# A change to a kernel

A Trainium2 kernel in raw Bass. Each change is traced through the code before it is run; then its result is given, and at the end why.

## The kernel

This version passes the check below. Parts that the changes do not touch are left out, as marked.

~~~python
from contextlib import ExitStack
import concourse.bass as bass
from concourse import mybir
F32 = mybir.dt.float32
# ... lines 5 to 10 stand in the diff
HEADS = 16
HD = D // HEADS
QUADS = 4
GROUPS = HEADS // QUADS
SLOT = 32
ONES = 3 * HD
EXPERTS = 8
EPS = 1e-5
def need(engine, semaphore, count):
    if not isinstance(count, int) or count > 0:
        engine.wait_ge(semaphore, count)
# ... lines 22 to 45 stand in the diff
                        sp.dma_start(X[:], t["x"].rearrange("b p d -> p b d")).then_inc(loaded, 16)
                        sp.wait_ge(loaded, 16)
                    @block.gpsimd
                    def _(pool):
                        nc.gpsimd.memset(QB[:].bitcast(F32), 0.0)
# ... lines 51 to 59 stand in the diff
                half = inner.enter_context(nc.sbuf_tensor(f"half_{tag}", [P, 3, B], F32))
                stats_done = inner.enter_context(nc.semaphore(f"stats_done_{tag}"))
                aggr_done = inner.enter_context(nc.semaphore(f"aggr_done_{tag}"))
                eps_done = inner.enter_context(nc.semaphore(f"eps_done_{tag}"))
                with nc.Block() as block:
                    @block.vector
                    def _(dve):
                        with dve.Fori(0, B) as b:
                            nc.vector.bn_stats(stats[:, b, :], X[:, b, :]).then_inc(stats_done, 1)
                        dve.wait_ge(stats_done, B)
                        V = nc.vector
# ... lines 71 to 82 left out
                    def _(pool):
                        pool.wait_ge(aggr_done, 6)
                        nc.gpsimd.tensor_scalar(rstd[:], rstd[:], 1.0, EPS, ALU.mult,
                                                ALU.add).then_inc(eps_done, 1)
                        pool.wait_ge(eps_done, 1)
                        nc.gpsimd.tensor_tensor(rstd[:], rstd[:], minus_half[:], ALU.pow)
        def attention(layer):
            tag = f"L{layer}"
            scale = (1.0 / D ** 0.5) if layer == 0 else HD ** -0.5
            with ExitStack() as inner:
                def isb(name, shape, dtype=F32):
                    return inner.enter_context(nc.sbuf_tensor(f"{name}_{tag}", shape, dtype))
                def sem(name):
                    return inner.enter_context(nc.semaphore(f"{name}_{tag}"))
# ... lines 97 to 107 left out
                XN = isb("XN", [P, 2, D])
# ... lines 109 to 118 left out
                NM = isb("NM", [P, 2, GROUPS, P])
                MX = isb("MX", [P, 2, HEADS])
                E = isb("E", [P, GROUPS, QUADS, P])
                OS = isb("OS", [P, 2, GROUPS, P])
# ... lines 123 to 125 left out
                bank_t, bank_q, bank_k, bank_o = banks[0], banks[1], banks[2], banks[7]
                bank_s, bank_st = banks[3:5], banks[5:7]
                params_in = sem("params_in")
# ... lines 129 to 132 left out
                xn_ready, xb_ready = sem("xn_ready"), sem("xb_ready")
                t_done, xct_ready = sem("t_done"), sem("xct_ready")
# ... lines 135 to 142 left out
                out_done, x_done = sem("out_done"), sem("x_done")
                N_PARAMS = 10
                def pipeline(engine, step):
                    for n in range(-2, 4):
                        step(n, n % 4)
                    with engine.Fori(0, (B - 8) // 4) as j:
                        for r in range(4):
                            step(4 * j + 4 + r, r)
                    for n in range(B - 4, B + 3):
                        step(n, n % 4)
                def exists(n, ahead):
                    return not isinstance(n, int) or 0 <= n + ahead < B
# ... lines 155 to 158 left out
                with nc.Block() as block:
# ... lines 160 to 172 left out
                        def step(n, r):
                            p, q = r % 2, 1 - r % 2
                            if exists(n, 1):
                                sp.wait_ge(k_ready, n + 2)
                                spread(KB, KS[:, (r + 1) % 4, :, :], q, kb_in)
                            if exists(n, -1):
                                sp.wait_ge(qa_ready, n)
                                spread(QB, QA[:, q, :, :], q, qb_in)
                            if exists(n, 2) and exists(n, 4):
                                sp.wait_ge(t_done, n + 3)
                                sp.dma_start(C[:, p, :], t["ctx"][n + 4]).then_inc(ctx_in[p], 16)
# ... lines 184 to 305 left out
                    def _(act):
# ... lines 307 to 313 left out
                        def step(n, r):
                            p, q = r % 2, 1 - r % 2
                            if exists(n, 1):
                                for bank, Z, b, done, ready, used in ((bank_k, ZK, bk, k_done, zk_ready, k_ready),
# ... lines 318 to 320 left out
                                    for g in range(GROUPS):
                                        ins = nc.scalar.activation(Z[:, q, g, :], bank[:, P * g:P * g + P], ACT.Identity,
                                                                   bias=b[:, g:g + 1])
# ... lines 324 to 345 left out
                    def _(dve):
# ... lines 347 to 352 left out
                        def step(n, r):
# ... lines 354 to 396 left out
                            if mid:
# ... lines 398 to 401 left out
                                nc.vector.tensor_scalar(high.bitcast(F32R), maxima, -1.0, None, ALU.mult).then_inc(nh_ready, 1)
                                dve.wait_ge(nh_ready, n + 1)
                                nc.vector.scalar_tensor_tensor(NM[:, p, :, ONES + 1:P:SLOT].bitcast(F32R), maxima, -1.0,
                                                               high, ALU.mult, ALU.subtract).then_inc(nm_ready, 1)
                            if exists(n, -3):
                                dve.wait_ge(out_done, n - 2)
                                dve.wait_ge(xb_ready, n - 2)
                                nc.vector.tensor_tensor(X[:, n - 3, :], bank_t[:, 0:P], XB[:, q, :],
                                                        ALU.add).then_inc(x_done, 1)
                        pipeline(dve, step)
# ... lines 412 to 424 stand in the diff
                T2 = isb("T2", [P, B, EXPERTS])
                T3 = isb("T3", [P, B, EXPERTS])
                R1 = isb("R1", [P, B])
# ... lines 428 to 438 stand in the diff
                    with engine.Fori(0, (NCH - 2) // 2) as j:
                        for u in range(2):
                            chunk(2 * j + 2 + u, u)
                with nc.Block() as block:
                    @block.sync
# ... lines 444 to 453 stand in the diff
                        def chunk(c, u):
                            pe.wait_ge(xn_ready, 4 * c + 4)
                            need(pe, xt_ready, c - 1)
                            for k in range(4):
                                mm = nc.tensor.transpose(bank_t[u][:, P * k:P * k + P], XN[:, u, k, :], ident[:])
                            mm.then_inc(t_done, 1)
                        chunks(pe, chunk)
                        pe.wait_ge(xt_ready, NCH)
                        for b in range(B):
# ... lines 463 to 468 stand in the diff
                            act.wait_ge(t_done, c + 1)
                            nc.scalar.activation(XT[:, bass.ds(4 * c, 4), :], bank_t[u][:].rearrange("p (k c) -> p k c", k=4),
                                                 ACT.Copy).then_inc(xt_ready, 1)
# ... lines 472 to 497 stand in the diff
                            then(V.tensor_tensor(T1[:], logits, gate_b[:].unsqueeze(1).to_broadcast([P, B, EXPERTS]), ALU.add))
                        else:
                            then(V.tensor_copy(T1[:], logits))
                        then(V.tensor_reduce(R1[:], T1[:], AX_X, ALU.max))
                        V.tensor_tensor(LG[:], T1[:], wide(R1), ALU.subtract).then_inc(exp_in, 1)
# ... lines 503 to 510 left out
                        then(V.scalar_tensor_tensor(T2[:], T3[:], 1.0, T2[:], ALU.is_equal, ALU.mult))
                        then(V.scalar_tensor_tensor(PR[:], T2[:], -2.0, T1[:], ALU.mult, ALU.add))
                        then(V.tensor_reduce(V2[:], PR[:], AX_X, ALU.max))
                        then(V.tensor_tensor(LG[:], PR[:], wide(V2), ALU.is_equal))
# ... lines 515 to 668 stand in the diff
                with nc.Block() as block:
                    @block.sync
                    def _(sp):
                        sp.dma_start(t["out"].rearrange("b p d -> p b d"), X[:]).then_inc(stored, 16)
                        sp.wait_ge(stored, 16)
        load_constants()
        for layer in range(2):
            layer_norm_stats(f"A{layer}")
            attention(layer)
# ... lines 678 to 683 stand in the diff
    a = {k: np.asarray(v) for k, v in inputs.items()}
    out = {"x": a["x"], "ctx": a["ctx_1024"]}
    def heads_out(w):
        v = np.zeros((D, GROUPS, QUADS, SLOT), w.dtype)
        for part in range(3):
# ... lines 689 to 692 left out
        for part in range(3):
# ... lines 694 to 712 left out
    out["L0_gateT"] = a["L0_ffn_gate_w"].T
    out["L1_gateT"] = a["L1_ffn_wg"].T
    out["L0_gateB"] = np.broadcast_to(a["L0_ffn_gate_b"], (P, EXPERTS))
# ... lines 716 to 723 stand in the diff
            full[:F] = dT
# ... lines 725 to 732 stand in the diff
    import concourse.bacc as _bacc
    from concourse import mybir as _mybir
    from concourse.bass_utils import run_bass_kernel_spmd as _run
# ... lines 736 to 740 left out
    shape = inputs["x"].shape
# ... lines 742 to 745 left out
~~~

## The check

Each version is built for the chip and then run in the instruction-level simulator with its race detector on. The run must end, and the outputs must be finite and agree with the reference within bounds. A version can fail by a data race, a semaphore race, a deadlock, NaN or inf, wrong values, a read of memory that it has not written, or a refusal by the build. The simulator fills memory that was never written with NaN and refuses most reads of bytes that still belong to an earlier tile. The race detector takes semaphore waits and drains, with what follows from them, as order. Queue order serves between TensorE's matmuls and transposes, except in the row-tile case below; on another engine it does not order a compute instruction's write after an earlier compute instruction's read, whatever the distance. It also counts as data races, when nothing orders them, two engines on one PSUM bank and 32-partition quadrant, reads included; two matmuls from different row tiles of one tiling mode into one bank and quadrant; and two Pool instructions in which different Q7 cores both read or both write the same 16 partitions, the cores being counted from each operand's start partition. A wait on an engine's compute instruction covers its earlier compute instructions. Most reads of SBUF or PSUM bytes last written under another tensor's name are refused, padding included.

## Change 1, to the kernel above

~~~diff
--- before.py
+++ after.py
@@ -5,6 +5,8 @@
 F32R = mybir.dt.float32r
 ALU = mybir.AluOpType
 ACT = mybir.ActivationFunctionType
+BF16 = mybir.dt.bfloat16
+I32 = mybir.dt.int32
 AX_X = mybir.AxisListType.X
 P = 128
 D = 128
@@ -22,24 +24,36 @@
 def build_program(nc, t):
     B = t["x"].shape[0]
     NCH = B // 4
-    CH = 4 * P
+    TOKENS = B * P
+    SUBTILES = 2 * B + EXPERTS
+    TRASH = 2 * TOKENS
+    ROUND = float(3 * 2 ** 22)
     with ExitStack() as ctx:
         def sb(name, shape):
             return ctx.enter_context(nc.sbuf_tensor(name, shape, F32))
         banks = [ctx.enter_context(nc.psum_tensor(f"bank{i}", [P, 512], F32)) for i in range(8)]
         X = sb("X", [P, B, D])
-        XT = sb("XT", [D, B, P])
-        comb = sb("comb", [P, B, EXPERTS])
+        weight = sb("weight", [P, 2, B])
         ident = sb("ident", [P, P])
         mean = sb("mean", [P, B])
         rstd = sb("rstd", [P, B])
         minus_half = sb("minus_half", [P, B])
+        earlier = sb("earlier", [P, P])
+        ones = sb("ones", [P, P])
+        count = sb("count", [P, P])
+        count_p = sb("count_p", [P, 1])
+        index = ctx.enter_context(nc.sbuf_tensor("index", [P, 2, SUBTILES], I32))
+        expert_of = ctx.enter_context(nc.sbuf_tensor("expert_of", [P, SUBTILES], I32))
+        xn_rows = nc.dram_tensor("xn_rows", [TOKENS, D], F32, kind="Internal").ap()
+        results = nc.dram_tensor("results", [TRASH + SUBTILES * P, D], F32, kind="Internal").ap()
         QB = ctx.enter_context(nc.sbuf_tensor("QB", [P, 2, GROUPS, QUADS, P], F32R))
         KB = ctx.enter_context(nc.sbuf_tensor("KB", [P, 2, GROUPS, QUADS, P], F32R))
         def load_constants():
             with ExitStack() as sems:
                 loaded = sems.enter_context(nc.semaphore("loaded_const"))
                 zeroed = sems.enter_context(nc.semaphore("ident_zeroed"))
+                count_i = sems.enter_context(nc.sbuf_tensor("count_i", [P, P], I32))
+                count_pi = sems.enter_context(nc.sbuf_tensor("count_pi", [P, 1], I32))
                 with nc.Block() as block:
                     @block.sync
                     def _(sp):
@@ -51,9 +65,16 @@
                         nc.gpsimd.memset(KB[:].bitcast(F32), 0.0)
                         nc.gpsimd.memset(minus_half[:], -0.5)
                         nc.gpsimd.memset(ident[:], 0.0).then_inc(zeroed, 1)
-                        pool.wait_ge(zeroed, 1)
+                        nc.gpsimd.memset(ones[:], 1.0).then_inc(zeroed, 1)
+                        nc.gpsimd.iota(count_i[:], [[1, P]], base=0, channel_multiplier=0).then_inc(zeroed, 1)
+                        nc.gpsimd.iota(count_pi[:], [[1, 1]], base=1, channel_multiplier=1).then_inc(zeroed, 1)
+                        pool.wait_ge(zeroed, 4)
                         nc.gpsimd.affine_select(out=ident[:], in_=ident[:], compare_op=ALU.not_equal, fill=1.0,
                                                 base=0, pattern=[[-1, P]], channel_multiplier=1)
+                        nc.gpsimd.affine_select(out=earlier[:], in_=ones[:], compare_op=ALU.is_gt, fill=0.0,
+                                                base=0, pattern=[[1, P]], channel_multiplier=-1)
+                        nc.gpsimd.tensor_copy(count[:], count_i[:])
+                        nc.gpsimd.tensor_copy(count_p[:], count_pi[:])
         def layer_norm_stats(tag):
             with ExitStack() as inner:
                 stats = inner.enter_context(nc.sbuf_tensor(f"stats_{tag}", [P, B, 6], F32))
@@ -412,13 +433,14 @@
         def route(layer):
             tag = f"R{layer}"
             with ExitStack() as inner:
-                def isb(name, shape):
-                    return inner.enter_context(nc.sbuf_tensor(f"{name}_{tag}", shape, F32))
+                def isb(name, shape, dtype=F32):
+                    return inner.enter_context(nc.sbuf_tensor(f"{name}_{tag}", shape, dtype))
                 def sem(name):
                     return inner.enter_context(nc.semaphore(f"{name}_{tag}"))
                 gate = isb("gate", [D, EXPERTS])
                 gate_b = isb("gate_b", [P, EXPERTS])
                 XN = isb("XN", [P, 2, 4, D])
+                XT = isb("XT", [D, B, P])
                 LG = isb("LG", [P, B, EXPERTS])
                 PR = isb("PR", [P, B, EXPERTS])
                 T1 = isb("T1", [P, B, EXPERTS])
@@ -428,11 +450,33 @@
                 V1 = isb("V1", [P, B])
                 V2 = isb("V2", [P, B])
                 KEEP = isb("KEEP", [P, B, EXPERTS])
-                bank_t, bank_l = banks[0:2], banks[2]
+                KEEPB = isb("KEEPB", [P, EXPERTS, B])
+                TOT = isb("TOT", [P, EXPERTS, B])
+                BEFORE = isb("BEFORE", [P, EXPERTS, B])
+                OVER = isb("OVER", [P, EXPERTS, B])
+                EDGE = isb("EDGE", [P, B])
+                tiles_of = isb("tiles_of", [P, EXPERTS])
+                tiles_to = isb("tiles_to", [P, EXPERTS])
+                SLOT_OF = isb("SLOT_OF", [P, 2 * B])
+                HI = isb("HI", [P, 2 * B])
+                LO = isb("LO", [P, 2 * B])
+                AT_LO = isb("AT_LO", [P, 2 * B, P], BF16)
+                AT_HI = isb("AT_HI", [P, 2 * B, SUBTILES], BF16)
+                WHO = isb("WHO", [P, 2 * B, 2, SUBTILES], BF16)
+                IDS = isb("IDS", [P, 2, SUBTILES])
+                UNUSED = isb("UNUSED", [P, SUBTILES])
+                ROW = isb("ROW", [P, 2, SUBTILES])
+                PASTEND = isb("PASTEND", [P, SUBTILES])
+                PAST = isb("PAST", [P, SUBTILES, EXPERTS - 1])
+                bank_t, bank_l, bank_r, bank_n, bank_i = banks[0:2], banks[2], banks[3], banks[4], banks[5]
                 params_in = sem("params_in")
                 xn_ready, t_done, xt_ready = sem("xn_ready"), sem("t_done"), sem("xt_ready")
                 lg_done, chain, exp_in, exp_out = sem("lg_done"), sem("chain"), sem("exp_in"), sem("exp_out")
-                keep_ready = sem("keep_ready")
+                keep_ready, picked, counted, placed = sem("keep_ready"), sem("picked"), sem("counted"), sem("placed")
+                rows_out = [sem("rows_out0"), sem("rows_out1")]
+                past_part = sem("past_part")
+                lo_ready, hi_ready, who_ready, ids_done = (sem("lo_ready"), sem("hi_ready"),
+                                                                     sem("who_ready"), sem("ids_done"))
                 def chunks(engine, chunk):
                     for c in range(2):
                         chunk(c, c)
@@ -444,10 +488,27 @@
                     def _(sp):
                         sp.dma_start(gate[:], t[f"L{layer}_gateT"]).then_inc(params_in, 16)
                         sp.dma_start(gate_b[:], t["L0_gateB"]).then_inc(params_in, 16)
+                        rows = xn_rows.rearrange("(b p) d -> p b d", p=P)
+                        def chunk(c, u):
+                            sp.wait_ge(xn_ready, 4 * c + 4)
+                            sp.dma_start(rows[:, bass.ds(4 * c, 4), :], XN[:, u, :, :]).then_inc(rows_out[u], 16)
+                        chunks(sp, chunk)
+                        for u in range(2):
+                            sp.wait_ge(rows_out[u], 16 * NCH // 2)
                     @block.gpsimd
                     def _(pool):
                         nc.gpsimd.memset(KEEP[:, :, 1:EXPERTS], 1.0)
                         nc.gpsimd.memset(KEEP[:, :, 0:1], 0.0).then_inc(keep_ready, 1)
+                        nc.gpsimd.memset(KEEPB[:, :, 1:B], 1.0)
+                        nc.gpsimd.memset(KEEPB[:, :, 0:1], 0.0)
+                        nc.gpsimd.tensor_scalar(PASTEND[:], count[:, 0:SUBTILES], float(P), float(TRASH), ALU.mult,
+                                                ALU.add).then_inc(past_part, 1)
+                        pool.wait_ge(past_part, 1)
+                        nc.gpsimd.tensor_tensor(PASTEND[:], PASTEND[:], count_p[:].to_broadcast([P, SUBTILES]), ALU.add)
+                        nc.gpsimd.tensor_scalar(EDGE[:], count[:, 0:B], float(P), None, ALU.mult).then_inc(keep_ready, 1)
+                        pool.wait_ge(hi_ready, 1)
+                        nc.gpsimd.tensor_tensor(WHO[:, :, 1, :], AT_HI[:],
+                                                count[:, 0:2 * B].unsqueeze(2).to_broadcast([P, 2 * B, SUBTILES]), ALU.mult).then_inc(who_ready, 1)
                     @block.tensor
                     def _(pe):
                         pe.wait_ge(params_in, 32)
@@ -463,6 +524,16 @@
                             mm = nc.tensor.matmul(bank_l[:, EXPERTS * b:EXPERTS * b + EXPERTS], XT[:, b, :], gate[:],
                                                   start=True, stop=True)
                         mm.then_inc(lg_done, 1)
+                        pe.wait_ge(picked, 1)
+                        chosen = T2[:].rearrange("p b e -> p (b e)")
+                        nc.tensor.matmul(bank_r[:, 0:B * EXPERTS], earlier[:], chosen, start=True, stop=True)
+                        nc.tensor.matmul(bank_n[:, 0:B * EXPERTS], ones[:], chosen, start=True, stop=True).then_inc(counted, 1)
+                        pe.wait_ge(lo_ready, 2)
+                        pe.wait_ge(who_ready, 2)
+                        for k in range(2 * B):
+                            mm = nc.tensor.matmul(bank_i[:, 0:2 * SUBTILES], AT_LO[:, k, :], WHO[:, k, :, :],
+                                                  start=(k == 0), stop=(k == 2 * B - 1))
+                        mm.then_inc(ids_done, 1)
                     @block.scalar
                     def _(act):
                         def chunk(c, u):
@@ -472,26 +543,30 @@
                         chunks(act, chunk)
                         act.wait_ge(exp_in, 1)
                         nc.scalar.activation(PR[:], LG[:], ACT.Exp).then_inc(exp_out, 1)
+                        act.wait_ge(hi_ready, 1)
+                        nc.scalar.activation(WHO[:, :, 0, :], AT_HI[:], ACT.Copy, scale=count_p[:]).then_inc(who_ready, 1)
                     @block.vector
                     def _(dve):
                         def chunk(c, u):
                             need(dve, t_done, c - 1)
+                            if not isinstance(c, int) or c >= 2:
+                                dve.wait_ge(rows_out[u], (c - u) * 8)
                             for k in range(4):
                                 nc.vector.tensor_scalar(XN[:, u, k, :], X[:, 4 * c + k, :],
                                                         mean[:, bass.ds(4 * c + k, 1)],
                                                         rstd[:, bass.ds(4 * c + k, 1)], ALU.subtract,
                                                         ALU.mult).then_inc(xn_ready, 1)
                         chunks(dve, chunk)
-                        count = [0]
+                        chained = [0]
                         def then(ins):
-                            count[0] += 1
+                            chained[0] += 1
                             ins.then_inc(chain, 1)
-                            dve.wait_ge(chain, count[0])
+                            dve.wait_ge(chain, chained[0])
                         V = nc.vector
                         def wide(a):
                             return a[:].unsqueeze(2).to_broadcast([P, B, EXPERTS])
                         dve.wait_ge(params_in, 32)
-                        dve.wait_ge(keep_ready, 1)
+                        dve.wait_ge(keep_ready, 2)
                         dve.wait_ge(lg_done, 1)
                         logits = bank_l[:, 0:B * EXPERTS].rearrange("p (b e) -> p b e", e=EXPERTS)
                         if layer == 0:
@@ -515,154 +590,270 @@
                         then(V.tensor_tensor_scan(T3[:].rearrange("p b e -> p (b e)"), KEEP[:].rearrange("p b e -> p (b e)"),
                                                   LG[:].rearrange("p b e -> p (b e)"), 0.0, ALU.mult, ALU.add))
                         then(V.scalar_tensor_tensor(LG[:], T3[:], 1.0, LG[:], ALU.is_equal, ALU.mult))
-                        then(V.tensor_tensor(T2[:], T2[:], LG[:], ALU.add))
-                        then(V.tensor_tensor(V1[:], V1[:], V2[:], ALU.add))
+                        then(V.tensor_copy(PR[:], T2[:]))
+                        V.tensor_tensor(T2[:], T2[:], LG[:], ALU.add).then_inc(picked, 1)
+                        then(V.tensor_tensor(R1[:], V1[:], V2[:], ALU.add))
                         if layer == 0:
-                            then(V.tensor_scalar(V1[:], V1[:], 1e-20, None, ALU.add))
-                        then(V.reciprocal(V2[:], V1[:]))
-                        then(V.tensor_tensor(T1[:], T1[:], T2[:], ALU.mult))
-                        then(V.tensor_tensor(comb[:], T1[:], wide(V2), ALU.mult))
+                            then(V.tensor_scalar(R1[:], R1[:], 1e-20, None, ALU.add))
+                        then(V.reciprocal(R1[:], R1[:]))
+                        then(V.tensor_tensor(weight[:, 0, :], V1[:], R1[:], ALU.mult))
+                        then(V.tensor_tensor(weight[:, 1, :], V2[:], R1[:], ALU.mult))
+                        def flat(a):
+                            return a[:].rearrange("p e b -> p (e b)")
+                        def by_expert(bank):
+                            return bank[:, 0:B * EXPERTS].rearrange("p (b e) -> p e b", e=EXPERTS)
+                        def over_batches(a):
+                            return a[:].unsqueeze(2).to_broadcast([P, EXPERTS, B])
+                        dve.wait_ge(counted, 1)
+                        then(V.tensor_copy(TOT[:], by_expert(bank_n)))
+                        then(V.tensor_tensor_scan(flat(BEFORE), flat(KEEPB), flat(TOT), 0.0, ALU.mult, ALU.add))
+                        then(V.tensor_tensor(OVER[:], BEFORE[:, :, B - 1:B].to_broadcast([P, EXPERTS, B]),
+                                             EDGE[:].unsqueeze(1).to_broadcast([P, EXPERTS, B]), ALU.is_gt))
+                        then(V.tensor_reduce(tiles_of[:], OVER[:], AX_X, ALU.add))
+                        then(V.tensor_tensor_scan(tiles_to[:], ones[:, 0:EXPERTS], tiles_of[:], 0.0, ALU.mult, ALU.add))
+                        then(V.tensor_tensor(BEFORE[:], BEFORE[:], TOT[:], ALU.subtract))
+                        then(V.tensor_tensor(tiles_of[:], tiles_to[:], tiles_of[:], ALU.subtract))
+                        then(V.scalar_tensor_tensor(BEFORE[:], over_batches(tiles_of), float(P), BEFORE[:], ALU.mult, ALU.add))
+                        then(V.tensor_tensor(BEFORE[:], BEFORE[:], by_expert(bank_r), ALU.add))
+                        slots = BEFORE[:].rearrange("p e b -> p b e")
+                        then(V.tensor_tensor(PR[:], PR[:], slots, ALU.mult))
+                        then(V.tensor_tensor(LG[:], LG[:], slots, ALU.mult))
+                        then(V.tensor_reduce(SLOT_OF[:, 0:B], PR[:], AX_X, ALU.add))
+                        then(V.tensor_reduce(SLOT_OF[:, B:2 * B], LG[:], AX_X, ALU.add))
+                        then(V.tensor_scalar(HI[:], SLOT_OF[:], 1.0 / P, -(P - 1) / (2.0 * P), ALU.mult, ALU.add))
+                        then(V.tensor_scalar(HI[:], HI[:], ROUND, None, ALU.add))
+                        then(V.tensor_scalar(HI[:], HI[:], ROUND, None, ALU.subtract))
+                        V.scalar_tensor_tensor(LO[:], HI[:], -float(P), SLOT_OF[:], ALU.mult, ALU.add).then_inc(placed, 1)
+                        V.tensor_tensor(AT_HI[:], count[:, 0:SUBTILES].unsqueeze(1).to_broadcast([P, 2 * B, SUBTILES]),
+                                        HI[:].unsqueeze(2).to_broadcast([P, 2 * B, SUBTILES]), ALU.is_equal).then_inc(hi_ready, 1)
+                        dve.wait_ge(placed, 1)
+                        for c in range(2):
+                            half = slice(B * c, B * c + B)
+                            V.tensor_tensor(AT_LO[:, half, :], count[:].unsqueeze(1).to_broadcast([P, B, P]),
+                                            LO[:, half].unsqueeze(2).to_broadcast([P, B, P]), ALU.is_equal).then_inc(lo_ready, 1)
+                        then(V.tensor_tensor(PAST[:], count[:, 0:SUBTILES].unsqueeze(2).to_broadcast([P, SUBTILES, EXPERTS - 1]),
+                                             tiles_to[:, 0:EXPERTS - 1].unsqueeze(1).to_broadcast([P, SUBTILES, EXPERTS - 1]),
+                                             ALU.is_ge))
+                        then(V.tensor_reduce(UNUSED[:], PAST[:], AX_X, ALU.add))
+                        then(V.tensor_copy(expert_of[:], UNUSED[:]))
+                        dve.wait_ge(ids_done, 1)
+                        then(V.tensor_copy(IDS[:], bank_i[:, 0:2 * SUBTILES].rearrange("p (a k) -> p a k", a=2)))
+                        then(V.tensor_scalar(UNUSED[:], IDS[:, 0, :], 0.5, None, ALU.is_lt))
+                        then(V.scalar_tensor_tensor(IDS[:, 0, :], IDS[:, 1, :], float(P), IDS[:, 0, :], ALU.mult, ALU.add))
+                        then(V.tensor_tensor(ROW[:, 1, :], UNUSED[:], PASTEND[:], ALU.mult))
+                        then(V.scalar_tensor_tensor(ROW[:, 1, :], IDS[:, 0, :], 1.0, ROW[:, 1, :], ALU.subtract, ALU.add))
+                        then(V.tensor_scalar(ROW[:, 0, :], IDS[:, 0, :], TOKENS + 0.5, -float(TOKENS), ALU.is_ge, ALU.mult))
+                        then(V.tensor_tensor(ROW[:, 0, :], ROW[:, 0, :], IDS[:, 0, :], ALU.add))
+                        then(V.tensor_scalar(UNUSED[:], UNUSED[:], count_p[:], -1.0, ALU.mult, ALU.add))
+                        then(V.tensor_tensor(ROW[:, 0, :], ROW[:, 0, :], UNUSED[:], ALU.add))
+                        then(V.tensor_copy(index[:], ROW[:]))
         def experts(layer):
             tag = f"F{layer}"
             tiles, F = (4, 102) if layer == 0 else (2, 128)
+            W = tiles * F
             KD = F + 1 if layer == 0 else F
             with ExitStack() as inner:
-                def isb(name, shape):
-                    return inner.enter_context(nc.sbuf_tensor(f"{name}_{tag}", shape, F32))
+                def isb(name, shape, dtype=F32):
+                    return inner.enter_context(nc.sbuf_tensor(f"{name}_{tag}", shape, dtype))
                 def sem(name):
                     return inner.enter_context(nc.semaphore(f"{name}_{tag}"))
-                gw = isb("gw", [D, EXPERTS, tiles, F])
-                uw = isb("uw", [D, EXPERTS, tiles, F])
+                w_low = isb("w_low", [D, 2, EXPERTS, W], F32R)
+                w_high = isb("w_high", [D, 2, EXPERTS, W], F32R)
                 dw = isb("dw", [KD, EXPERTS, tiles, D])
-                gb = isb("gb", [F, EXPERTS * tiles])
-                ub = isb("ub", [F, EXPERTS * tiles])
-                GS = isb("GS", [P, 2, CH])
-                HP = isb("HP", [P, 2, CH])
-                H = isb("H", [P, 2, tiles, CH])
+                XG = isb("XG", [P, 4, D])
+                XH = isb("XH", [D, 2, P], F32R)
+                XL = isb("XL", [D, 2, P], F32R)
+                GS = isb("GS", [P, 2, W])
+                US = isb("US", [P, 2, W])
+                H = isb("H", [P, 2, W])
+                HT = isb("HT", [P, 2, tiles, P])
+                Y = isb("Y", [P, 4, D])
+                if layer == 0:
+                    bias = isb("bias", [P, 2, EXPERTS, W])
+                    HP = isb("HP", [P, 2, W])
                 params_in, ones_done = sem("params_in"), sem("ones_done")
-                g_done, u_done, gs_ready, hp_ready, h_ready = (sem("g_done"), sem("u_done"), sem("gs_ready"),
-                                                               sem("hp_ready"), sem("h_ready"))
+                high_ready, low_ready = sem("high_ready"), sem("low_ready")
+                xg_in = [sem(f"xg_in{i}") for i in range(4)]
+                y_out = [sem(f"y_out{i}") for i in range(4)]
+                t_done, xh_ready, xl_ready = sem("t_done"), sem("xh_ready"), sem("xl_ready")
+                g_done, u_done, gs_ready, us_ready = sem("g_done"), sem("u_done"), sem("gs_ready"), sem("us_ready")
+                hp_ready, h_ready = sem("hp_ready"), sem("h_ready")
                 if layer == 1:
-                    h_ready = hp_ready
-                y_done, x_done = sem("y_done"), sem("x_done")
-                bank_g, bank_u, bank_y = banks[0:2], banks[2:4], banks[4:6]
-                NT = EXPERTS * tiles
-                n_params = 5 if layer == 0 else 3
+                    h_ready = us_ready
+                ht_done, ht_ready, y_done, y_ready = sem("ht_done"), sem("ht_ready"), sem("y_done"), sem("y_ready")
+                bank_t, bank_ht = banks[0], banks[1]
+                bank_g, bank_u, bank_y = banks[2:4], banks[4:6], banks[6:8]
+                N_PARAMS = 4 if layer == 0 else 3
+                S = SUBTILES
+                def pipeline(engine, step):
+                    for n in range(-1, 8):
+                        step(n, n % 4)
+                    with engine.Fori(0, (S - 12) // 4) as j:
+                        for r in range(4):
+                            step(4 * j + 8 + r, r)
+                    for n in range(S - 4, S + 2):
+                        step(n, n % 4)
+                def exists(n, ahead):
+                    return not isinstance(n, int) or 0 <= n + ahead < S
+                def ring(n, r):
+                    return (n - r) * 4 + 16
                 with nc.Block() as block:
                     @block.sync
                     def _(sp):
-                        sp.dma_start(gw[:], t[f"L{layer}_gpT"]).then_inc(params_in, 16)
-                        sp.dma_start(uw[:], t[f"L{layer}_upT"]).then_inc(params_in, 16)
+                        for i, name in enumerate(("gpT", "upT")):
+                            sp.dma_start(w_low[:, i, :, :].bitcast(F32), t[f"L{layer}_{name}"]).then_inc(params_in, 16)
                         sp.dma_start(dw[:], t[f"L{layer}_downT"]).then_inc(params_in, 16)
                         if layer == 0:
-                            sp.dma_start(gb[:], t["L0_gpB"]).then_inc(params_in, 16)
-                            sp.dma_start(ub[:], t["L0_upB"]).then_inc(params_in, 16)
+                            sp.dma_start(bias[:], t["L0_biasB"]).then_inc(params_in, 16)
                     @block.gpsimd
                     def _(pool):
-                        nc.gpsimd.memset(H[:], 1.0).then_inc(ones_done, 1)
+                        nc.gpsimd.memset(HT[:], 1.0).then_inc(ones_done, 1)
+                        def gather(n):
+                            need(pool, t_done, n - 3)
+                            pool.indirect_dma_start(XG[:, n % 4, :], None, xn_rows,
+                                                    bass.IndirectOffsetOnAxis(index[:, 0, n:n + 1], 0)).then_inc(xg_in[n % 4], 16)
+                        def scatter(n):
+                            pool.wait_ge(y_ready, n + 1)
+                            pool.indirect_dma_start(results, bass.IndirectOffsetOnAxis(index[:, 1, n:n + 1], 0),
+                                                    Y[:, n % 4, :], None).then_inc(y_out[n % 4], 16)
+                        for n in range(S + 3):
+                            if n < S:
+                                gather(n)
+                            if n >= 3 + 3:
+                                scatter(n - 6)
+                        for n in range(S - 3, S):
+                            scatter(n)
+                        for i in range(4):
+                            pool.wait_ge(y_out[i], 16 * S // 4)
                     @block.tensor
                     def _(pe):
-                        pe.wait_ge(params_in, 16 * n_params)
+                        pe.wait_ge(high_ready, 1)
+                        pe.wait_ge(low_ready, 1)
                         pe.wait_ge(ones_done, 1)
-                        def down(c, e, base):
-                            pe.wait_ge(h_ready, base * NT + tiles * (e + 1))
-                            if e >= 2:
-                                pe.wait_ge(x_done, base * EXPERTS + e - 1)
-                            elif not isinstance(base, int) or base:
-                                pe.wait_ge(x_done, base * EXPERTS + e - 1)
-                            for k in range(4):
+                        def step(n, r):
+                            u, v = r % 2, 1 - r % 2
+                            if exists(n, 1):
+                                pe.wait_ge(xg_in[(r + 1) % 4], ring(n + 1, (r + 1) % 4))
+                                need(pe, xl_ready, n + 1)
+                                nc.tensor.transpose(bank_t[:, 0:P], XG[:, (r + 1) % 4, :], ident[:]).then_inc(t_done, 1)
+                            if exists(n, 0):
+                                e = pe.value_load(expert_of[0:1, bass.ds(n, 1)], min_val=0, max_val=EXPERTS - 1)
+                                pe.wait_ge(xl_ready, n + 1)
+                                for i, (bank, free, done) in enumerate(((bank_g[u], gs_ready, g_done),
+                                                                        (bank_u[u], us_ready, u_done))):
+                                    need(pe, free, n - 1)
+                                    for k, (x, w) in enumerate(((XH, w_high), (XL, w_high), (XH, w_low))):
+                                        mm = nc.tensor.matmul(bank[:, 0:W], x[:, u, :], w[:, i, e, :], start=(k == 0), stop=(k == 2))
+                                    mm.then_inc(done, 1)
+                            if exists(n, -2):
+                                e = pe.value_load(expert_of[0:1, bass.ds(n - 2, 1)], min_val=0, max_val=EXPERTS - 1)
+                                pe.wait_ge(ht_ready, n - 1)
+                                need(pe, y_ready, n - 3)
                                 for j in range(tiles):
                                     K = KD if j == 0 else F
-                                    mm = nc.tensor.matmul(bank_y[e % 2][:, P * k:P * k + P],
-                                                          H[0:K, e % 2, j, P * k:P * k + P], dw[0:K, e, j, :],
+                                    mm = nc.tensor.matmul(bank_y[u][:, 0:D], HT[0:K, u, j, :], dw[0:K, e, j, :],
                                                           start=(j == 0), stop=(j == tiles - 1))
-                            mm.then_inc(y_done, 1)
-                        def chunk(c, base):
-                            xs = XT[:, bass.ds(4 * c, 4), :]
-                            for e in range(EXPERTS):
+                                mm.then_inc(y_done, 1)
+                            if exists(n, -1):
+                                pe.wait_ge(h_ready, n)
                                 for j in range(tiles):
-                                    m = e * tiles + j
-                                    first = isinstance(base, int) and base == 0
-                                    if m >= 2 or not first:
-                                        pe.wait_ge(gs_ready, base * NT + m - 1)
-                                    nc.tensor.matmul(bank_g[m % 2][0:F, :], gw[:, e, j, :], xs,
-                                                     start=True, stop=True).then_inc(g_done, 1)
-                                    if m >= 2 or not first:
-                                        pe.wait_ge(hp_ready, base * NT + m - 1)
-                                    nc.tensor.matmul(bank_u[m % 2][0:F, :], uw[:, e, j, :], xs,
-                                                     start=True, stop=True).then_inc(u_done, 1)
-                                if e >= 1:
-                                    down(c, e - 1, base)
-                            down(c, EXPERTS - 1, base)
-                        chunk(0, 0)
-                        with pe.Fori(1, NCH) as c:
-                            chunk(c, c)
+                                    mm = nc.tensor.transpose(bank_ht[0:F, P * j:P * j + P], H[:, v, F * j:F * j + F], ident[:])
+                                mm.then_inc(ht_done, 1)
+                        pipeline(pe, step)
                     @block.scalar
                     def _(act):
-                        if layer == 0:
-                            act.wait_ge(params_in, 16 * n_params)
+                        act.wait_ge(params_in, 16 * N_PARAMS)
                         act.wait_ge(ones_done, 1)
-                        def chunk(c, base):
-                            first = isinstance(base, int) and base == 0
-                            for m in range(NT + 1):
-                                if m < NT:
-                                    act.wait_ge(g_done, base * NT + m + 1)
-                                    if m >= 2 or not first:
-                                        act.wait_ge(hp_ready, base * NT + m - 1)
-                                    if layer == 0:
-                                        nc.scalar.activation(GS[0:F, m % 2, :], bank_g[m % 2][0:F, :], ACT.Identity,
-                                                             bias=gb[:, m:m + 1]).then_inc(gs_ready, 1)
-                                    else:
-                                        nc.scalar.activation(GS[0:F, m % 2, :], bank_g[m % 2][0:F, :],
-                                                             ACT.Silu).then_inc(gs_ready, 1)
-                                if layer == 0 and m >= 1:
-                                    k = m - 1
-                                    e, j = k // tiles, k % tiles
-                                    act.wait_ge(hp_ready, base * NT + k + 1)
-                                    if j == 0 and (e >= 2 or not first):
-                                        act.wait_ge(y_done, base * EXPERTS + e - 1)
-                                    nc.scalar.activation(H[0:F, e % 2, j, :], HP[0:F, k % 2, :],
-                                                         ACT.Silu).then_inc(h_ready, 1)
-                        chunk(0, 0)
-                        with act.Fori(1, NCH) as c:
-                            chunk(c, c)
+                        nc.scalar.activation(w_high[:], w_low[:].bitcast(F32), ACT.Copy).then_inc(high_ready, 1)
+                        def step(n, r):
+                            u, v = r % 2, 1 - r % 2
+                            if exists(n, 1):
+                                act.wait_ge(t_done, n + 2)
+                                need(act, u_done, n)
+                                nc.scalar.activation(XH[:, v, :], bank_t[:, 0:P], ACT.Copy).then_inc(xh_ready, 1)
+                            if layer == 1 and exists(n, 0):
+                                act.wait_ge(g_done, n + 1)
+                                need(act, us_ready, n - 1)
+                                nc.scalar.activation(GS[:, u, :], bank_g[u][:, 0:W], ACT.Silu).then_inc(gs_ready, 1)
+                            if exists(n, -2):
+                                act.wait_ge(y_done, n - 1)
+                                if exists(n, -6):
+                                    act.wait_ge(y_out[(r + 2) % 4], ring(n - 6, (r + 2) % 4))
+                                nc.scalar.activation(Y[:, (r + 2) % 4, :], bank_y[u][:, 0:D], ACT.Copy).then_inc(y_ready, 1)
+                            if exists(n, -1):
+                                act.wait_ge(ht_done, n)
+                                need(act, y_done, n - 2)
+                                nc.scalar.activation(HT[0:F, v, :, :], bank_ht[0:F, 0:tiles * P].rearrange("p (j k) -> p j k", j=tiles),
+                                                     ACT.Copy).then_inc(ht_ready, 1)
+                            if layer == 0 and exists(n, 0):
+                                act.wait_ge(hp_ready, n + 1)
+                                need(act, ht_done, n - 1)
+                                nc.scalar.activation(H[:, u, :], HP[:, u, :], ACT.Silu).then_inc(h_ready, 1)
+                        pipeline(act, step)
                     @block.vector
                     def _(dve):
-                        if layer == 0:
-                            dve.wait_ge(params_in, 16 * n_params)
-                        dve.wait_ge(ones_done, 1)
-                        def update(c, e, base):
-                            dve.wait_ge(y_done, base * EXPERTS + e + 1)
-                            for k in range(4):
-                                if k == 0 and not (isinstance(base, int) and base == 0 and e == 0):
-                                    dve.wait_ge(x_done, base * EXPERTS + e)
-                                ins = nc.vector.scalar_tensor_tensor(
-                                    X[:, 4 * c + k, :], bank_y[e % 2][:, P * k:P * k + P],
-                                    comb[:, 4 * c + k, e:e + 1], X[:, 4 * c + k, :], ALU.mult, ALU.add)
-                            ins.then_inc(x_done, 1)
-                        def chunk(c, base):
-                            first = isinstance(base, int) and base == 0
-                            for m in range(NT):
-                                e, j = m // tiles, m % tiles
-                                dve.wait_ge(gs_ready, base * NT + m + 1)
-                                dve.wait_ge(u_done, base * NT + m + 1)
-                                if layer == 0:
-                                    if m >= 2 or not first:
-                                        dve.wait_ge(h_ready, base * NT + m - 1)
-                                    nc.vector.scalar_tensor_tensor(HP[0:F, m % 2, :], bank_u[m % 2][0:F, :],
-                                                                   ub[:, m:m + 1], GS[0:F, m % 2, :], ALU.add,
-                                                                   ALU.mult).then_inc(hp_ready, 1)
-                                else:
-                                    if j == 0 and (e >= 2 or not first):
-                                        dve.wait_ge(y_done, base * EXPERTS + e - 1)
-                                    nc.vector.tensor_tensor(H[0:F, e % 2, j, :], bank_u[m % 2][0:F, :],
-                                                            GS[0:F, m % 2, :], ALU.mult).then_inc(hp_ready, 1)
-                                if e >= 1 and j == tiles - 1:
-                                    update(c, e - 1, base)
-                            update(c, EXPERTS - 1, base)
-                        chunk(0, 0)
-                        with dve.Fori(1, NCH) as c:
-                            chunk(c, c)
+                        dve.wait_ge(high_ready, 1)
+                        nc.vector.tensor_tensor(w_low[:], w_low[:].bitcast(F32), w_high[:].bitcast(F32),
+                                                ALU.subtract).then_inc(low_ready, 1)
+                        def step(n, r):
+                            u, v = r % 2, 1 - r % 2
+                            if exists(n, 1):
+                                dve.wait_ge(xh_ready, n + 2)
+                                need(dve, u_done, n)
+                                nc.vector.tensor_tensor(XL[:, v, :], bank_t[:, 0:P], XH[:, v, :].bitcast(F32),
+                                                        ALU.subtract).then_inc(xl_ready, 1)
+                            if exists(n, 0) and layer == 0:
+                                e = dve.value_load(expert_of[0:1, bass.ds(n, 1)], min_val=0, max_val=EXPERTS - 1)
+                                dve.wait_ge(g_done, n + 1)
+                                need(dve, hp_ready, n - 1)
+                                nc.vector.tensor_tensor(GS[:, u, :], bank_g[u][:, 0:W], bias[:, 0, e, :], ALU.add).then_inc(gs_ready, 1)
+                                dve.wait_ge(u_done, n + 1)
+                                nc.vector.tensor_tensor(US[:, u, :], bank_u[u][:, 0:W], bias[:, 1, e, :], ALU.add).then_inc(us_ready, 1)
+                                dve.wait_ge(us_ready, n + 1)
+                                need(dve, h_ready, n - 1)
+                                nc.vector.tensor_tensor(HP[:, u, :], GS[:, u, :], US[:, u, :], ALU.mult).then_inc(hp_ready, 1)
+                            if exists(n, 0) and layer == 1:
+                                dve.wait_ge(u_done, n + 1)
+                                dve.wait_ge(gs_ready, n + 1)
+                                need(dve, ht_done, n - 1)
+                                nc.vector.tensor_tensor(H[:, u, :], bank_u[u][:, 0:W], GS[:, u, :], ALU.mult).then_inc(us_ready, 1)
+                        pipeline(dve, step)
+        def combine(layer):
+            QUARTER = B // 4
+            with ExitStack() as inner:
+                R = inner.enter_context(nc.sbuf_tensor(f"R_C{layer}", [P, 2, B, D], F32))
+                landed = [inner.enter_context(nc.semaphore(f"landed{i}_C{layer}")) for i in range(4)]
+                first_done = inner.enter_context(nc.semaphore(f"first_done_C{layer}"))
+                with nc.Block() as block:
+                    @block.sync
+                    def _(sp):
+                        rows = results[0:TRASH].rearrange("(c b p) d -> p c b d", c=2, p=P)
+                        for i in range(4):
+                            for c in range(2):
+                                part = slice(QUARTER * i, QUARTER * i + QUARTER)
+                                sp.dma_start(R[:, c, part, :], rows[:, c, part, :]).then_inc(landed[i], 16)
+                    @block.vector
+                    def _(dve):
+                        for i in range(4):
+                            dve.wait_ge(landed[i], 32)
+                            for c in range(2):
+                                if c == 1:
+                                    dve.wait_ge(first_done, QUARTER * (i + 1))
+                                with dve.Fori(QUARTER * i, QUARTER * i + QUARTER) as b:
+                                    ins = nc.vector.scalar_tensor_tensor(X[:, b, :], R[:, c, b, :], weight[:, c, bass.ds(b, 1)],
+                                                                         X[:, b, :], ALU.mult, ALU.add)
+                                    if c == 0:
+                                        ins.then_inc(first_done, 1)
+        def clear_semaphores():
+            used = sorted(nc.released_uncleared_semaphores)
+            with nc.Block() as block:
+                @block.gpsimd
+                def _(pool):
+                    first = used[0]
+                    for number, following in zip(used, used[1:] + [None]):
+                        if following != number + 1:
+                            pool.sem_clear(range(first, number + 1))
+                            first = following
         def store():
             with ExitStack() as sems:
                 stored = sems.enter_context(nc.semaphore("stored"))
@@ -678,6 +869,9 @@
             layer_norm_stats(f"F{layer}")
             route(layer)
             experts(layer)
+            combine(layer)
+            if layer == 0:
+                clear_semaphores()
         store()
 def _layouts(inputs):
     import numpy as np
@@ -716,8 +910,8 @@
     for n, g, u, dn, tiles in ((0, "L0_ffn_gp_w", "L0_ffn_up_w", "L0_ffn_down_w", 4),
                                (1, "L1_ffn_w1", "L1_ffn_w3", "L1_ffn_w2", 2)):
         F = a[g].shape[1] // tiles
-        out[f"L{n}_gpT"] = a[g].transpose(2, 0, 1).reshape(D, EXPERTS, tiles, F)
-        out[f"L{n}_upT"] = a[u].transpose(2, 0, 1).reshape(D, EXPERTS, tiles, F)
+        out[f"L{n}_gpT"] = a[g].transpose(2, 0, 1)
+        out[f"L{n}_upT"] = a[u].transpose(2, 0, 1)
         dT = a[dn].transpose(2, 0, 1).reshape(tiles, F, EXPERTS, D).transpose(1, 2, 0, 3)
         if n == 0:
             full = np.zeros((F + 1, EXPERTS, tiles, D), dT.dtype)
@@ -725,8 +919,7 @@
             full[F, :, 0, :] = a["L0_ffn_down_b"]
             dT = full
         out[f"L{n}_downT"] = dT
-    out["L0_gpB"] = a["L0_ffn_gp_b"].reshape(EXPERTS * 4, 102).T
-    out["L0_upB"] = a["L0_ffn_up_b"].reshape(EXPERTS * 4, 102).T
+    out["L0_biasB"] = np.broadcast_to(np.stack([a["L0_ffn_gp_b"], a["L0_ffn_up_b"]]), (P, 2, EXPERTS, a["L0_ffn_gp_b"].shape[1]))
     return {k: np.ascontiguousarray(v) for k, v in out.items()}
 def kernel(**inputs):
     import numpy as _np
~~~

### Trace

**1. Hunks in order.**
- Header: BF16, I32.
- Globals: `XT`, `comb`, `CH` go; `weight`, `earlier`, `ones`, `count`, `count_p`, `index`, `expert_of` and DRAM `xn_rows`, `results` come.
- Constants: Pool iotas, two `affine_select`, copies.
- `route`: local `XT`, `rows_out` stores, slot arithmetic, banks 3 to 5.
- `experts`: gather, F32R split, expert read from a register, scatter; banks 0 to 7.
- `combine`, `clear_semaphores`: new. Layouts: `gpT`, `upT`, `biasB`.

**2. Constants.** `zeroed` gets four increments (ident, ones, two iotas), and `pool.wait_ge(zeroed, 4)` precedes every reader. `earlier[p,j]` keeps 1 where j − p > 0, so as lhsT it counts earlier partitions. `count_p` is p + 1. All Pool operands start at partition 0, so each core keeps to its own partitions.

**3. Size of B.** B is not printed. `count[:, 0:SUBTILES]` needs 2B + 8 ≤ 128, and `(S - 12) // 4` and `16 * S // 4` need S divisible by 4. B = 32 gives S = 72, NCH = 8 and fits. B = 64 would overrun `count`; the printed lines do not settle it. With B = 32, `experts` at layer 0 holds about 52 KiB of w, 26 of bias, 16 of dw, 32 of QB/KB and 16 of X, plus about 28 of small buffers: far below 208 KiB.

**4. XN rows out.** Can DVE overwrite XN while its store runs? Chunk 2 (u=0) waits `rows_out[0]` at 16, chunk 3 waits `rows_out[1]` at (3−1)·8 = 16, chunk 6 waits 48: exactly the earlier stores of that slot. The sync engine ends on 16·8/2 = 64 for each, so `xn_rows` has landed before the next block.

**5. Counting.** DVE copies `T2` to `PR` (first choice), then adds `LG` and increments `picked`. PE writes banks 3 and 4; `counted` is on the second matmul and covers the first. `T2` is not written again. `V1` is still the maximum when `weight[:, 0, :]` reads it, because the sum now goes to `R1`. Each DVE instruction with a bank input has only one PSUM input.

**6. Slots.** `KEEPB` restarts the scan at b = 0. DVE waits `keep_ready` 2, whose second increment is on `EDGE`, after KEEPB and PASTEND. Edges 0, 128, … give ceil(total/128) tiles. The sum is at most 64 + 7 = 71, below 72. For slot 128k + l, HI rounds k + l/128 − 127/256, from k − 0.496 to k + 0.496, so it gives k. LO is l.

**7. One-hot matmul.** `who_ready` has one increment from Pool and one from ACT, and PE waits for both. The two write disjoint halves of WHO after `hi_ready`. Values up to 128 and 63 are exact in bf16. The sums give p + 1 and the pair number. Output is 144 columns, inside one bank. A used slot gives `IDS` 1 to 8192: gather row id − 1 modulo 4096, scatter row id − 1. An unused slot gives gather row p and scatter row TRASH + 128k + p. All scatter rows are distinct and in bounds.
`expert_of` sums seven comparisons, so 0 to 7.

**8. Weight split.** DMA fills `w_low` as F32; ACT waits all of `params_in` (64 or 48; four or three DMAs) and writes `w_high` as F32R; DVE subtracts in place after `high_ready`. PE waits `high_ready`, `low_ready` and `ones_done`, so `dw` has landed by the chain through ACT. DVE's bias reads follow the same chain. The ones row of HT (row 102) is never overwritten, as ACT writes `HT[0:F]`.

**9. Gather ring.** Gather(4) waits `t_done` 1, the transpose of tile 0. PE at n = −1 has r = 3 and waits `xg_in[0]` at ring(0,0) = 16. At n = 11, it waits `xg_in[0]` at 12·4 + 16 = 64, the fourth gather there. At n = 70 the tile is 71, slot 3: 68·4 + 16 = 288 = 16·18. Only one gather per slot is in flight.

**10. Experts, buffer by buffer.** Could a slot be reused early?
- bank 0: next transpose waits `xl_ready` n+1, and XL waits `xh_ready`, so ACT and DVE reads are also apart.
- XH/XL: tile n+1 waits `u_done` n, the last matmul of tile n−1, after both g and u.
- bank_g/bank_u: wait `gs_ready`, `us_ready` n−1, tile n−2's reads.
- bank 1: before tile n−1's transposes PE waits `ht_ready` n−1 in its `exists(n, -2)` part. At n = 1 there is no earlier tile.
- HT: `y_done` n−2, tile n−3. bank_y: `y_ready` n−3, tile n−4.
- GS, US: `hp_ready` n−1; HP: `h_ready` n−1; H: `ht_done` n−1. In layer 1 `h_ready` is `us_ready`, raised by the H write.
Each count names the tile that last held the slot.

**11. Scatter ring.** Y of tile n−2 uses slot (r+2)%4 and waits ring(n−6): for tile 4 that is 16 on `y_out[0]`. The loop scatters 0 to S−4 and the second loop S−3 to S−1: all 72. Final waits are 16·18 = 288.

**12. Can it deadlock?** Pool issues gather(n), then scatter(n−6). PE step n first needs gather(n+1), behind scatter(n−6), which needs Y(n−6) from ACT step n−4, fed by PE step n−4. ACT's Y(n−2) needs scatter(n−6), behind gather(n), which needs `t_done` n−3. ACT in step n waits on PE step n at most; PE's `h_ready` n needs ACT step n−1. DVE's XL(n+1) needs ACT's XH, first in that step. Every edge points back. The tail 68 to 73 finishes tile 71 at n = 73.

**13. Scatters against one another.** Two scatters are in flight unordered. By step 7 their rows are disjoint, so no byte is shared; a detector that took all of `results` per scatter would object, which the printed lines do not show.

**14. Combine and clear.** `landed[i]` at 32 needs both DMAs; c = 1 waits `first_done` 8, 16, 24, 32, so each X slice is ordered. All rows below TRASH have been scattered. `clear_semaphores` stands in its own block, after blocks whose DMA completions are waited: `rows_out`, `xg_in`, `y_out`, `landed`. Whether the block boundary drains compute increments, and how the builder keeps the released list, is not printed.

**15. Layouts.** `transpose(2,0,1)` gives [D, 8, W]; column F·j + f matches `dT`'s reshape by (tiles, F). `biasB` is [P, 2, 8, 408]. Layer 0 still forms Silu of the product of the two biased halves.

**16. Weighing.** No printed line yields a fault. The riskiest new access is the indirect scatter into `results`, closed by the distinct rows that `V.tensor_copy(index[:], ROW[:])` stores and by the `y_out` waits. Remaining doubt: the size B, the released-semaphore list and unprinted uses of removed names. The forecast is a pass.

Verdict before the run: it passes the check (chance of passing: 77 in 100).

### Result

The version passed the check.

## Why change 1 passed

A near version failed with a data race:

~~~text
RaceCondition: Single-core race (core 0)
WRITE(results) without proper synchronization with prior op WRITE(results) that updates y_out0_F0 to 288, but this WRITE only waited on y_out0_F0 >= 272. Both are SDMA packets (numbered per (queue, engine) ring, over the whole run, in the order their producers registered them): prior is packet #140 on SWDGE queue 0 (qPoolDynamic) engine 0; current is packet #141 on SWDGE queue 0 (qPoolDynamic) engine 0: same ring (engine 0), but no packet from #140 up to (not including) #141 carries DMB or WB, and a bit on the later packet itself orders nothing before it. Remedy: DMB or WB on the earlier packe [cut]
[cut]
~~~

From that version to this one (the hunks that bear on the fault; 3 others are left out):

~~~diff
--- before.py
+++ after.py
@@ -46,5 +46,5 @@
         expert_of = ctx.enter_context(nc.sbuf_tensor("expert_of", [P, SUBTILES], I32))
         xn_rows = nc.dram_tensor("xn_rows", [TOKENS, D], F32, kind="Internal").ap()
-        results = nc.dram_tensor("results", [TRASH + P, D], F32, kind="Internal").ap()
+        results = nc.dram_tensor("results", [TRASH + SUBTILES * P, D], F32, kind="Internal").ap()
         QB = ctx.enter_context(nc.sbuf_tensor("QB", [P, 2, GROUPS, QUADS, P], F32R))
         KB = ctx.enter_context(nc.sbuf_tensor("KB", [P, 2, GROUPS, QUADS, P], F32R))
@@ -467,5 +467,5 @@
                 UNUSED = isb("UNUSED", [P, SUBTILES])
                 ROW = isb("ROW", [P, 2, SUBTILES])
-                PASTP = isb("PASTP", [P, 1])
+                PASTEND = isb("PASTEND", [P, SUBTILES])
                 PAST = isb("PAST", [P, SUBTILES, EXPERTS - 1])
                 bank_t, bank_l, bank_r, bank_n, bank_i = banks[0:2], banks[2], banks[3], banks[4], banks[5]
@@ -475,4 +475,5 @@
                 keep_ready, picked, counted, placed = sem("keep_ready"), sem("picked"), sem("counted"), sem("placed")
                 rows_out = [sem("rows_out0"), sem("rows_out1")]
+                past_part = sem("past_part")
                 lo_ready, hi_ready, who_ready, ids_done = (sem("lo_ready"), sem("hi_ready"),
                                                                      sem("who_ready"), sem("ids_done"))
@@ -501,5 +502,8 @@
                         nc.gpsimd.memset(KEEPB[:, :, 1:B], 1.0)
                         nc.gpsimd.memset(KEEPB[:, :, 0:1], 0.0)
-                        nc.gpsimd.tensor_scalar(PASTP[:], count_p[:], 1.0, float(TRASH), ALU.mult, ALU.add)
+                        nc.gpsimd.tensor_scalar(PASTEND[:], count[:, 0:SUBTILES], float(P), float(TRASH), ALU.mult,
+                                                ALU.add).then_inc(past_part, 1)
+                        pool.wait_ge(past_part, 1)
+                        nc.gpsimd.tensor_tensor(PASTEND[:], PASTEND[:], count_p[:].to_broadcast([P, SUBTILES]), ALU.add)
                         nc.gpsimd.tensor_scalar(EDGE[:], count[:, 0:B], float(P), None, ALU.mult).then_inc(keep_ready, 1)
                         pool.wait_ge(hi_ready, 1)
@@ -636,10 +640,10 @@
                         then(V.tensor_copy(IDS[:], bank_i[:, 0:2 * SUBTILES].rearrange("p (a k) -> p a k", a=2)))
                         then(V.tensor_scalar(UNUSED[:], IDS[:, 0, :], 0.5, None, ALU.is_lt))
-                        then(V.tensor_scalar(UNUSED[:], UNUSED[:], PASTP[:], -1.0, ALU.mult, ALU.add))
                         then(V.scalar_tensor_tensor(IDS[:, 0, :], IDS[:, 1, :], float(P), IDS[:, 0, :], ALU.mult, ALU.add))
-                        then(V.tensor_tensor(ROW[:, 1, :], IDS[:, 0, :], UNUSED[:], ALU.add))
-                        then(V.tensor_scalar(ROW[:, 0, :], ROW[:, 1, :], float(TOKENS), -float(TOKENS), ALU.is_ge, ALU.mult))
-                        then(V.tensor_scalar(UNUSED[:], ROW[:, 1, :], float(TRASH), -float(TOKENS), ALU.is_ge, ALU.mult))
-                        then(V.tensor_tensor(ROW[:, 0, :], ROW[:, 0, :], ROW[:, 1, :], ALU.add))
+                        then(V.tensor_tensor(ROW[:, 1, :], UNUSED[:], PASTEND[:], ALU.mult))
+                        then(V.scalar_tensor_tensor(ROW[:, 1, :], IDS[:, 0, :], 1.0, ROW[:, 1, :], ALU.subtract, ALU.add))
+                        then(V.tensor_scalar(ROW[:, 0, :], IDS[:, 0, :], TOKENS + 0.5, -float(TOKENS), ALU.is_ge, ALU.mult))
+                        then(V.tensor_tensor(ROW[:, 0, :], ROW[:, 0, :], IDS[:, 0, :], ALU.add))
+                        then(V.tensor_scalar(UNUSED[:], UNUSED[:], count_p[:], -1.0, ALU.mult, ALU.add))
                         then(V.tensor_tensor(ROW[:, 0, :], ROW[:, 0, :], UNUSED[:], ALU.add))
                         then(V.tensor_copy(index[:], ROW[:]))
~~~

The place that could most easily break is the pair of scatters in flight together. `scatter(n)` waits only for `y_ready`, which says that the Y tile is filled, not that any of the three scatters just before it into `results` has landed. A slot's `y_out` is waited four tiles later, before ACT refills Y, so neighbouring scatters are unordered. The Trainium skill's DMA page says that the same queue or engine does not order two DMAs; only the completion semaphore does.

What keeps it right is that no two scatters of one layer name one row. Used slots get their own rows below `TRASH`. Unused slot p of tile k gets TRASH + 128k + p through `PASTEND`, and `results` has `TRASH + SUBTILES * P` rows.

In the near version `PASTP[:]` was one column, so an unused slot p of every tile wrote row TRASH + p. Its message fits: y_out0 at 288 = 16·18 is the eighteenth scatter on slot 0, tile 68. The later write knew only 272, which is tile 64's count. The message does not name that later scatter; packet #141 directly follows #140, so it is likely tile 69. Both packets sit on one ring with no barrier, which the checker does not take as order. The deciding rule is in the skill page and the message; the disjoint rows are in the code.

On a chip. No chip run of this version is shown, and a pass in the simulator leaves that open.

The trace in hindsight. The forecast was right. Steps 7 and 13 decided it: distinct scatter rows, and two scatters in flight with nothing between them.

One step is false in part. Step 10: "GS, US: `hp_ready` n−1" holds for layer 0 only; in layer 1 nothing increments `hp_ready`, and GS is guarded by `need(act, us_ready, n - 1)`, which still names tile n−2.

The message's 288 agrees with S = 72, hence B = 32, which step 3 took as an example. The pass settles step 13's doubt: the detector does not take each scatter as all of `results`. Step 14's doubt about the block boundary and the builder's list rested on unprinted code; the pass settles it for the simulator only.

To carry over. When padding slots of an indirect scatter are sent to dump rows, check that two scatters in flight together never share such a row, or that a wait on the earlier one's completion semaphore stands between them.
